# A change to a kernel

A Trainium2 kernel in raw Bass. Each change is traced through the code before it is run; then its result is given, and at the end why.

## The inputs

The reference program's inputs, by name, type and shape:

~~~text
x: float32 [16, 256, 256]
ctx_1024: float32 [16, 256, 256]
mask_BxS2_bk0: bool [16, 256]
L0_attn_ln1_w: float32 [256]
L0_attn_ln1_b: float32 [256]
L0_attn_q_w: float32 [256, 256]
L0_attn_q_b: float32 [256]
L0_attn_k_w: float32 [256, 256]
L0_attn_k_b: float32 [256]
L0_attn_v_w: float32 [256, 256]
L0_attn_v_b: float32 [256]
L0_attn_o_w: float32 [256, 256]
L0_attn_o_b: float32 [256]
L0_attn_ln2_w: float32 [256]
L0_attn_ln2_b: float32 [256]
L0_attn_fc_w: float32 [1024, 256]
L0_attn_fc_b: float32 [1024]
L0_attn_proj_w: float32 [256, 1024]
L0_attn_proj_b: float32 [256]
L0_xattn_Wq: float32 [256, 256]
L0_xattn_bq: float32 [256]
L0_xattn_Wk: float32 [256, 256]
L0_xattn_bk: float32 [256]
L0_xattn_Wv: float32 [256, 256]
L0_xattn_bv: float32 [256]
L0_xattn_Wo: float32 [256, 256]
L0_xattn_bo: float32 [256]
L0_ffn_ew: float32 [6, 3]
L0_ffn_act_w: float32 [6]
L0_ffn_We: float32 [20, 256, 256]
L0_ffn_be: float32 [20, 256]
L0_ffn_Wq: float32 [6, 256, 256]
L0_ffn_Wk: float32 [6, 256, 256]
L0_ffn_Wv: float32 [6, 256, 256]
L0_ffn_Wo: float32 [6, 256, 256]
L0_ffn_ln_g: float32 [256]
L0_ffn_ln_b: float32 [256]
L1_attn_Wq: float32 [256, 256]
L1_attn_Wv: float32 [256, 256]
L1_attn_q_norm_w: float32 [16, 16]
L1_attn_v_norm_w: float32 [16, 16]
L1_xattn_Wq: float32 [256, 256]
L1_xattn_bq: float32 [256]
L1_xattn_Wkv: float32 [512, 256]
L1_xattn_bkv: float32 [512]
L1_xattn_qn_w: float32 [16]
L1_xattn_qn_b: float32 [16]
L1_xattn_kn_w: float32 [16]
L1_xattn_kn_b: float32 [16]
L1_xattn_Wo: float32 [256, 256]
L1_xattn_bo: float32 [256]
L1_ffn_w_freq_real: float32 [256, 256]
L1_ffn_w_freq_imag: float32 [256, 256]
L1_ffn_bias: float32 [256]
~~~

## The kernel

This version passes the check below. Parts that the changes do not touch are left out, as marked.

~~~python
from contextlib import ExitStack
import numpy as np
import concourse.bass as bass
from concourse import mybir
F32 = mybir.dt.float32
BF16 = mybir.dt.bfloat16
U8 = mybir.dt.uint8
ALU = mybir.AluOpType
ACT = mybir.ActivationFunctionType
AX = mybir.AxisListType.X
P = 128
NB = 16
S = 256
D = 256
NS = 4
NC = D // P
NH = 16
DH = D // NH
FH = 8
NODES = 6
MAX_PREV = 5
WINDOW = 64
SPAN = P + WINDOW
MASKED = -1e30
EXP_SET = "natural_log_exp_and_others"
GELU_SET = "gelu_and_others"
def cell_plan():
    plan, first = [], 0
    for c in range(NODES):
        n = min(c + 1, MAX_PREV)
        plan.append(((first + n - 1, first, first + n // 2), (c - 1, c - n, c - n + n // 2)))
        first += n
    return plan
CELL = cell_plan()
W_LOADED = (["a_q", "a_k", "a_v", "a_o"] + [f"fc{j}" for j in range(4)] + [f"proj{j}" for j in range(4)]
# ... lines 36 to 38 left out
STREAMED = W_LOADED[:20]
RING = 4
W_GROUPS = {"c": (20, 32), "y": (32, 34)}
W_COMPUTED = [f"{n}{c}" for c in range(NODES) for n in ("cq", "ck", "cv")] + ["fourier"]
WSLOT = {n: RING + i for i, n in enumerate(W_LOADED[20:] + W_COMPUTED)}
USED_BY = {("a_qkv", 0): ("a_q",), ("a_qkv", 1): ("a_k",), ("a_qkv", 2): ("a_v",), ("a_o", 0): ("a_o",),
# ... lines 45 to 47 left out
W_SETUP = ["wr", "wi", "cos", "sin", "nsin"] + [f"{n}{c}" for c in range(NODES)
                                                for n in ("eqT", "ekT", "evT", "wq", "wk", "wv")]
NODE_LOADS = ("eqT", "wq", "ekT", "wk", "evT", "wv")
COLS = (["ln1_w", "ln1_b", "ln2_w", "ln2_b"] + [f"fc_b{j}" for j in range(4)] + ["x_bq", "x_bk", "x_bv"]
        + [f"{n}{c}" for c in range(NODES) for n in ("bq", "bk", "bv")]
        + ["r_vw", "r_qw", "y_qw", "y_qb", "y_kw", "y_kb", "y_bv"])
CSLOT = {n: i for i, n in enumerate(COLS)}
ROWS = ["a_qb", "a_kb", "a_vb", "a_ob", "proj_b", "x_bo", "ln_g", "ln_b", "y_bq", "y_bk", "y_bo", "f_b", "n5_b"]
FIRST_ROWS = 3
RSLOT = {n: i for i, n in enumerate(ROWS)}
SEEDS = (981929, 264616, 376881, 660340, 622402, 125658, 701981, 998496, 712956, 113630)
SLOTS = 10
X, CT, XT = 0, 1, 2
Z = 7
A_QKV, ELU, MIX, BIG1, BIG2 = (3, 4, 5), (6, 7), 6, (7, 8), (9, 2)
X1, Z2, HIDDEN = 4, 5, 6
X_K, X_V, X_Q = (3, 5), (6, 7), 8
HOME = {-1: XT, 0: 1, 1: 5, 2: 7, 3: 5, 4: XT, 5: 9}
C_K, C_V, C_Q = 3, 6, 8
SQUARES, R_Q, R_QT, R_V, STATE, R_OUT = (4, 7), 8, (4, 7), (6, 3), 8, 9
Y_K, Y_K_SQ, Y_KT, MASKS = 5, 7, (4, 7), 8
Y_Q, Y_Q_SQ, Y_QT, Y_V = 9, 5, (1, 5), (6, 3)
CTX = 9
NMT = {"x": 4, "c": 4, "y": 8}
OUT = 7
PIECES = 16
PH = NC * NH // PIECES
PT0 = NS * SLOTS
SETUP0 = (NS - 1) * SLOTS
SSLOT = {f"{n}{c}": SETUP0 + 6 * (c % 3) + j for c in range(NODES) for j, n in enumerate(NODE_LOADS)}
SSLOT.update({n: SETUP0 + j for j, n in enumerate(W_SETUP[:5] + ["arT", "aiT"])})
SWAP = [(lane + DH) % 32 for lane in range(32)]
BANKS, HALVES, LONG = 8, 2, 2
def quad(n):
    if n < 4:
        return "x", None, n // 2, n % 2
    if n < 16:
        return "c", (n - 4) // 2, (n - 4) % 2, None
    return "y", None, (n - 16) // 2, n % 2
def setup_steps():
    steps = []
    def do(engine, op, a, us, *needs, takes=(), frees=()):
        steps.append((engine, op, a, us, needs, takes, frees))
        return engine, op, a
    def folded(op, a, us, engine, out_us, *needs, also=()):
        p = do("PE", op, a, us, *needs, takes=("misc",))
        return do(engine, op, a, out_us, p, *also, frees=((p, 0),))
    w, node, cb, last, scale = {}, {}, [], {}, []
    def fold(c):
        node[c] = do("SP", "node", c, 4.8, *last.get(c - 3, ()))
        for j, n in enumerate("qkv"):
            folded("fold", (n, c), 1.8, "ACT" if j % 2 else "DVE", 0.6, node[c])
        cb.append(folded("cb", c, 4.8, "DVE", 0.2, node[c]))
        last[c] = tuple(("PE", "fold", (n, c)) for n in "qkv") + (("PE", "cb", c),)
# ... lines 102 to 118 left out
def entry_steps():
    steps = []
    def do(engine, op, a, us, *needs, takes=(), frees=()):
        steps.append((engine, op, a, us, needs, takes, frees))
        return engine, op, a
    def through(op, a, us, engine, out_us, *needs, also=()):
        p = do("PE", op, a, us, *needs, takes=("misc",))
        return do(engine, op, a, out_us, p, *also, frees=((p, 0),))
    def layer_norm(n, ready, *also):
        st = do("DVE", "ln_st", n, 1.0, ready)
        r = do("ACT", "ln_r", n, 0.42, st)
        return do("DVE", "ln_n", n, 0.66 if n != 5 else 1.7, r, *also)
# ... lines 131 to 166 left out
    x_v = through("x_v", 0, 1.75, "ACT", 0.56, clear)
    x_q = through("x_q", 0, 1.75, "ACT", 0.72, x_t)
    xb = do("POOL", "x+x_bo", 0, 1.25, x_t, ("DVE", "ob", 0))
    st_done, nm_done, part = {}, {}, {}
    def heads(n, q, k, v):
        kind, c, f, par = quad(n)
        b = do("PE", "s", n, 0.88 if kind != "x" else 1.4, q, k, *((nm_done[n - 2],) if n >= 2 else ()),
               takes=("score", "score"))
        maxed = [do("DVE", "s", (n, p), 1.13 if kind != "x" else 0.87, b, frees=((b, p),)) for p in range(2)]
        maxed = [do("DVE", "split", n, 0.36, *maxed)]
        b = do("PE", "nm", n, 0.2, *maxed, *((st_done[n - 2],) if n >= 2 else ()), takes=("misc",))
        nm_done[n] = b
        nm = do("ACT", "nm", n, 0.28, b, frees=((b, 0),))
        s = st_done[n] = do("PE", "st", n, 1.12 if kind != "x" else 1.6, nm,
                            *(("PE", "fold", (k, c)) for k in "qkv" for c in (4, 5)), ("PE", "cb", 4), ("PE", "cb", 5),
                            takes=("score", "kept", "half"))
        e = [do("ACT", "exp", (n, p), 0.91 if kind != "x" else 0.7, s, frees=((s, p),)) for p in range(2)]
        both = (do("DVE", "add", n, 1.2, *e),) if kind == "c" else ()
        pv = do("PE", "pv", n, 1.3 if kind == "c" else 0.9, *e, *both, v,
                frees=((s, 2),))
        if par == 0:
            part[n] = do("ACT", "part", n, 0.7, pv, frees=((s, "rest"),))
            return pv
        if par == 1:
            sums = do("DVE", "sums", n, 1.35, pv, part[n - 1], frees=((s, "rest"),))
            r = do("ACT", "norm", n, 0.75, sums, kept)
            return do("DVE", "norm", n, 0.34, r)
        r = do("ACT", "norm", n, 0.75, pv, kept)
        return do("DVE", "norm", n, 0.34, r, frees=((s, "rest"),))
# ... lines 196 to 201 left out
    def keys(c):
        ck[c] = through("ck", c, 1.75, "ACT", 0.72, node[CELL[c][1][1]], ("ACT", "fold", ("k", c)),
                        ("DVE", "cb", c), *((st_done[2 * c + 2], st_done[2 * c + 3]) if c else ()))
    def values(c):
        cv[c] = through("cv", c, 1.75, "ACT", 0.5, node[CELL[c][1][2]], ("DVE", "fold", ("v", c)),
                        *((("PE", "pv", 2 * c + 2), ("PE", "pv", 2 * c + 3)) if c else ()))
# ... lines 208 to 250 left out
        pv = do("PE", "rpv", f, 1.35, state, m0, m1, *((("PE", "rpv", f - 1),) if f else ()), frees=((p0, 0),))
# ... lines 252 to 275 left out
def program_plan():
# ... lines 277 to 279 left out
    after, left, freed_by = [[] for _ in steps], [0] * len(steps), [[] for _ in steps]
    for n, (_, _, _, _, needs, _, frees) in enumerate(steps):
# ... lines 282 to 295 left out
    def neighbours(left, u):
        return (u > 0 and left[u - 1]) + (u + 1 < BANKS and left[u + 1])
    def apart(e, i, n):
        return e != "PE" and any(j != "rest" and isinstance(held[i, m][j][1], tuple) and held[i, m][j][1][1] - held[i, m][j][1][0] > 1
                                 for m, j in freed_by[n])
    def pick(takes):
        bank_left, half_left, units = list(bank), list(half), []
        for kind in takes:
# ... lines 304 to 335 left out
            bank[u] = is_free
        else:
            bank[u] = is_free if kind == "ctx" else bank[u]
            long_held[0] += -1 if is_free else 1
    held = {}
    mode = ["full"]
    shift = {"s": "rows", "st": "rows", "rs": "rows", "nm": "columns", "pv": "columns", "ps": "columns", "rpv": "columns"}
    def kept_mode(n):
        return steps[n][0] != "PE" or shift.get(steps[n][1], "full") == mode[0]
    waiting, plan, idle, started, used = {}, {}, {}, {}, []
    for e in ("SP", "PE", "DVE", "ACT", "POOL"):
        waiting[e], plan[e], idle[e], started[e] = [], [], True, []
    events = [(0.0, 0, i, first) for i in range(NS - 1)] + [(0.0, 0, -1, n) for n in range(len(setup)) if not left[n]]
    while events:
# ... lines 350 to 406 left out
PLAN, STREAM = program_plan()
class Dry:
    def _self(self, *a, **k):
        return self
    matmul = transpose = activation = copy = preload_act_table_set = tensor_tensor = tensor_scalar = _self
    scalar_tensor_tensor = tensor_reduce = reciprocal = tensor_copy = bn_stats = bn_aggr = memset = _self
    affine_select = dma_start = stream_shuffle = wait_ge = then_inc = drain = _self
class Signal:
    def __init__(self, sem, step=1):
        self.sem, self.step, self.n = sem, step, 0
def build(nc, x, ctx_in, mask, w_all, w_setup, cols, rows, ew, act_w, out):
    ctx = ExitStack()
    with ctx:
        def sb(name, shape, dt=F32):
            return ctx.enter_context(nc.sbuf_tensor(name, shape, dt))
        def signal(name, step=1):
            return Signal(ctx.enter_context(nc.semaphore(name)), step)
        W = sb("weights", [P, RING + len(WSLOT), NC, D])
        work = sb("work", [P, NS * SLOTS + 8, NC * D])
        col = sb("col", [P, NC, len(COLS)])
        row = sb("row", [P, len(ROWS), D])
        ident = sb("ident", [P, P])
        ident_bf = sb("ident_bf", [P, P], BF16)
        band = sb("band", [P, NC, SPAN], BF16)
# ... lines 431 to 434 left out
        mine = sb("mine", [P, 4])
        em = sb("em", [P, 2])
        m16 = sb("m16", [P, 2])
        eps = sb("eps", [P, 3])
        ones = sb("ones", [P, P])
        ones_bf = sb("ones_bf", [P, P], BF16)
        ewb = sb("ewb", [P, 3 * NODES])
        ews = sb("ews", [P, NODES, 3])
        actb = sb("actb", [P, NODES])
        cb = sb("cb", [P, 3, NODES, NC])
        nb = sb("nb", [P, NODES, NC])
        xbk = sb("xbk", [P, 2, NC])
        xbq = sb("xbq", [P, NC])
# ... lines 448 to 454 left out
        banks = ctx.enter_context(nc.psum_tensor("banks", [P, BANKS, 512], F32))
        added = sb("added", [P, HALVES, 4, S])
        small = [dict(
            st=sb(f"st{s}", [P, NC, 6]), mv=sb(f"mv{s}", [P, NC, 2]), lnv=sb(f"lnv{s}", [P, NC]),
            rstd=sb(f"rstd{s}", [P, NC]), head=sb(f"head{s}", [P, 3, NC, NH]),
            nmx=sb(f"nmx{s}", [P, 2, NC, P]),
            kept=sb(f"kept{s}", [P, 3]), mrow8=sb(f"mrow8{s}", [P, S], U8),
        ) for s in range(NS)]
# ... lines 463 to 484 left out
        counted, home, half_of, before, streamed_to = {}, {}, {}, {}, {}
        def tell(sig, *key):
            sig.n += sig.step
            counted[key] = (sig.sem, sig.n)
            return sig.sem, sig.step
        def when(*key):
            return counted.get(key, (None, 1))
        def lead(u):
            return u[0] if isinstance(u, tuple) else u
        def unit(u):
            return [banks[:, b, :] for b in u] if isinstance(u, tuple) else banks[:, u, :]
        def at(*key):
            return unit(home.get(key, 0))
        def spans(*key):
            u = home.get(key, (0, 1))
            if u[1] == u[0] + 1:
                return [(0, 2, banks[:, u[0]:u[0] + 2, :])]
            return [(j, j + 1, banks[:, u[j]:u[j] + 1, :]) for j in range(2)]
        def freed(*key):
            return evicted[lead(home.get(key, 0))].sem, 1
        def wslot(name):
            return W[:, WSLOT[name] if name in WSLOT else streamed_to.get(name, 0), :, :]
        def wflat(name):
            return W[:, WSLOT[name], :, :].rearrange("p c n -> p (c n)")
        def sslot(name):
            return work[:, SSLOT[name], :].rearrange("p (c n) -> p c n", c=NC)
        def c_(name, c):
            return col[:, c, CSLOT[name]:CSLOT[name] + 1]
        def cpair(name):
            return col[:, :, CSLOT[name]]
        def r1(name):
            return row[:, RSLOT[name], :]
        def r_(name):
            return row[:, RSLOT[name], :].unsqueeze(1).broadcast_to([P, NC, D])
        def slot(s, i):
            return work[:, s * SLOTS + i, :].rearrange("p (c n) -> p c n", c=NC)
        def flat(s, i, n=1):
            return work[:, s * SLOTS + i:s * SLOTS + i + n, :].rearrange("p a n -> p (a n)")
        def by_head(s, i):
            return slot(s, i).rearrange("p c (h d) -> p (c h) d", d=DH)
        def parity(t, par):
            return t.rearrange("p c (j w d) -> p (c j) w d", w=2, d=DH)[:, :, par, :]
        def hstat(s, j):
            return small[s]["head"][:, j].rearrange("p c h -> p (c h)")
        def halves(t):
            return t[:, :].rearrange("p (c n) -> p c n", c=NC)
        def of_entry(dram, i):
            return dram[i].rearrange("(c p) n -> p c n", p=P)
        def pt(half, g, n=1):
            return work[:, PT0 + 4 * half + g:PT0 + 4 * half + g + n, :]
        def nmax(s, n, part=0):
            return small[s]["nmx"][:, n % 2].rearrange("p c (g r) -> p g c r", r=32)[:, :, :, part]
        def nmax_parts(s, n, c, g):
            return small[s]["nmx"].bitcast(BF16)[:, n % 2, c].rearrange("p (n h) -> p n h", h=2)[:, 32 * g:32 * g + 32, 1]
        def nmax_upper(s, n, part):
            return small[s]["nmx"].bitcast(BF16)[:, n % 2].rearrange("p c (g r h) -> p g c r h", r=32, h=2)[:, :, :, part, 1]
        def stored_nmax(s, n):
            return slot(s, NMT[quad(n)[0]])[:, n % 2, :].bitcast(BF16)[:, 0:S]
        def queries(kind, kc):
            return slice(kc * WINDOW, kc * WINDOW + SPAN) if kind == "x" else slice(0, S)
        def operands(s, n):
            kind, c, f, par = quad(n)
            if kind == "x":
                return slot(s, X_Q), slot(s, X_K[par]), slot(s, X_V[par])
            if kind == "c":
                return slot(s, C_Q), slot(s, C_K), slot(s, C_V)
            return slot(s, Y_QT[par]), slot(s, Y_KT[par]), slot(s, Y_V[par])
        def ctx_out(s, n):
            kind, c, f, par = quad(n)
            return slot(s, CTX)[:, f, :]
        def pair_sums(s, n):
            return slot(s, XT)[:, quad(n)[2], :]
        def mix_views(s, p):
            c, h = p // (PIECES // NC), (p % (PIECES // NC)) * PH
            q = slot(s, A_QKV[0])[:, c, :].rearrange("p (h d) -> p h d", d=DH)[:, h:h + PH, :]
            k = slot(s, A_QKV[1])[:, c, :].rearrange("p (h d) -> p h d", d=DH)
            v = slot(s, A_QKV[2])[:, c, :].rearrange("p (h d) -> p d h", d=DH)
            mix = slot(s, MIX)[:, c, :].rearrange("p (h g) -> p h g", g=NH)[:, h:h + PH, :]
            big1 = flat(s, BIG1[p % 2]).rearrange("p (h g d) -> p h g d", g=NH, d=DH)
            big2 = flat(s, BIG2[p % 2]).rearrange("p (h g d) -> p h g d", g=NH, d=DH)
            return q, k, v, mix, big1, big2
        LN = {1: (X, Z, 0), 2: (X1, Z2, 0), 3: (X, X, 0), 4: (X, X, 0), 5: (HOME[5], HOME[5], 1),
              6: (X, X, 0), 7: (X, X, 0), 8: (X, X, 0), 9: (X, OUT, 0)}
        LN_READY = {1: ("x",), 2: ("a_o",), 3: ("down",), 4: ("x_o",), 5: ("node", 5), 6: ("ln_n", 5),
                    7: ("r_o",), 8: ("y_o",), 9: ("f",)}
        FOURIER = (("arT", (("wr", "cos"), ("wi", "sin")), 1.0), ("aiT", (("wi", "cos"), ("wr", "nsin")), 1.0),
                   ("fourier", (("arT", "cos"), ("aiT", "nsin")), 1.0 / D))
        def tensor(e):
# ... lines 573 to 575 left out
            def once(*key):
                if key not in met:
                    met.add(key)
                    e.wait_ge(*when(*key))
            def arrived(*names):
                for w in names:
                    e.wait_ge(*when("streamed", w, i))
                    streamed_to[w] = STREAM[w, i][0]
            uses, holder, halves_used, picked = [0] * BANKS, [None] * BANKS, [None] * HALVES, []
            def take(kind, *key):
                u = picked.pop(0)
                taken = u if kind == "score" else (u,)
                for earlier in sorted({holder[b] for b in taken if holder[b]}):
                    e.wait_ge(evicted[earlier[0]].sem, earlier[1])
                first = lead(u)
                uses[first] += 1
                for b in taken:
                    holder[b] = (first, uses[first])
                counted[key], home[key] = (evicted[first].sem, uses[first]), u
                return unit(u)
            def book(i, n):
                half = picked.pop(0)
                half_of[i, n], before[i, n] = half, halves_used[half]
                halves_used[half] = (i, n)
            def transposes(b, src):
                for f in range(NC):
                    for c in range(NC):
                        ins = e.transpose(b[:, f * 256 + c * P:f * 256 + c * P + P],
                                          src[:, c, f * P:f * P + P], ident[:, :])
                return ins
            def tokens(b, w, xin, start=True, stop=True, closed=True):
                for m in range(NC):
                    for k in range(NC):
                        ins = e.matmul(b[:, m * 256:m * 256 + 256], xin[:, k, m * P:m * P + P],
                                       wslot(w)[:, k, :], start=(k == 0 and (m == 0 or closed)) if start else False,
                                       stop=(k == NC - 1 and (m == NC - 1 or closed)) if stop else False)
                return ins
            def features(b, w, xin, start=True, stop=True, closed=True):
                for m in range(NC):
                    for k in range(NC):
                        ins = e.matmul(b[:, m * 256:m * 256 + 256], wslot(w)[:, k, m * P:m * P + P],
                                       xin[:, k, :], start=(k == 0 and (m == 0 or closed)) if start else False,
                                       stop=(k == NC - 1 and (m == NC - 1 or closed)) if stop else False)
                return ins
            def banded(b, count):
                for j in range(count):
                    e.matmul(b[j // 2][j % 2].rearrange("p (c n) -> p c n", c=NC)[:, :, 0:SPAN], ident_bf[:, :],
                             band[:, :, :], start=True, stop=False)
            def product(b, pairs):
                for m in range(NC):
                    k = 0
                    for left, right in pairs:
                        for kc in range(NC):
                            ins = e.matmul(b[:, m * 256:m * 256 + 256], sslot(left)[:, kc, m * P:m * P + P],
                                           sslot(right)[:, kc, :], start=(k == 0), stop=(k == NC * len(pairs) - 1))
                            k += 1
                return ins
            for i, op, a, units in PLAN["PE"]:
# ... lines 634 to 739 left out
                elif op == "s":
# ... lines 741 to 746 left out
                        e.wait_ge(*when("y_q_t", i))
                        e.wait_ge(*when("y_k_t", 1, i))
                    elif kind == "c":
                        e.wait_ge(*when("cq", c, i))
                        e.wait_ge(*when("ck", c, i))
                    b = [take("score", "max", a, 0, i), take("score", "max", a, 1, i)]
                    if kind == "x":
                        banded(b, 4)
                    for cc in range(NC):
                        kk = queries(kind, cc)
                        for g in range(4):
                            ins = e.matmul(b[g // 2][g % 2][:, cc * 256:cc * 256 + kk.stop - kk.start],
                                           q[32 * g:32 * g + 32, f, cc * P:cc * P + P],
                                           k[32 * g:32 * g + 32, f, kk], start=(kind != "x"),
                                           stop=(kind != "x" or cc == NC - 1), tile_position=(32 * g, 0))
                            if cc == NC - 1 and g == 1:
                                ins.then_inc(*tell(pe[s], "s mm", a, 0, i))
                    ins.then_inc(*tell(pe[s], "s mm", a, 1, i))
                elif op == "nm":
                    e.wait_ge(*when("split", a, i))
                    b = take("misc", "nm", a, i)
                    for c in range(NC):
                        for g in range(4):
                            ins = e.matmul(b[32 * g:32 * g + 32, c * P:c * P + P], nmax_parts(s, a, c, g), ident_bf[:, :],
                                           start=True, stop=True, tile_position=(0, 32 * g))
                    ins.then_inc(*tell(pe[s], "nm mm", a, i))
                elif op == "st":
                    kind, c, f, par = quad(a)
                    q, k, v = operands(s, a)
                    b = [take("score", "exp", a, 0, i), take("score", "exp", a, 1, i)]
                    book(i, a)
                    if kind == "x":
                        banded(b, 4)
                    e.wait_ge(*when("nm", a, i))
                    for kc in range(NC):
                        qq = queries(kind, kc)
                        o = slice(kc * 256, kc * 256 + qq.stop - qq.start)
                        for g in range(4):
                            e.matmul(b[g // 2][g % 2][:, o], k[32 * g:32 * g + 32, f, kc * P:kc * P + P],
                                     q[32 * g:32 * g + 32, f, qq], start=(kind != "x"), stop=False,
                                     tile_position=(32 * g, 0))
                        for g in range(4):
                            ins = e.matmul(b[g // 2][g % 2][:, o], ones_bf[32 * g:32 * g + 3, :],
                                           stored_nmax(s, a)[32 * g:32 * g + 3, qq], start=False,
                                           stop=(kind != "x" or kc == NC - 1), tile_position=(32 * g, 0))
                            if kc == NC - 1 and g == 1:
                                ins.then_inc(*tell(pe[s], "st mm", a, 0, i))
                    ins.then_inc(*tell(pe[s], "st mm", a, 1, i))
                elif op == "pv":
                    kind, c, f, par = quad(a)
                    q, k, v = operands(s, a)
                    e.wait_ge(*when("exp", a, 0, i))
                    e.wait_ge(*when("exp", a, 1, i))
                    if kind == "c":
                        e.wait_ge(*when("cv", c, i))
                    else:
                        e.wait_ge(*when(f"{kind}_v", i))
                    picked[:] = [home["exp", a, 1, i][0]]
                    b = take("ctx", "norm", a, i)
                    half = half_of[i, a]
                    for kc in range(NC):
                        for g in range(4):
                            left, right = v[:, kc, 128 * f + 32 * g:128 * f + 32 * g + 32], pt(half, g)[:, 0, :]
                            qq = queries(kind, kc)
                            cut = SPAN if kind == "x" and kc else qq.stop
                            for lo, hi in ((qq.start, cut), (cut, qq.stop))[:1 + (cut < qq.stop)]:
                                ins = e.matmul(b[32 * g:32 * g + 32, lo:hi], left,
                                               right[:, kc * 256 + lo - qq.start:kc * 256 + hi - qq.start],
                                               start=(kc == 0), stop=(kind != "c" and kc == NC - 1 and hi == qq.stop),
                                               tile_position=(0, 32 * g))
                    if kind == "c":
                        e.wait_ge(*when("added", a, i))
                        for g in range(4):
                            ins = e.matmul(b[32 * g:32 * g + 32, S:2 * S], ones[:, 0:32], added[:, half, g, :],
                                           start=False, stop=True, tile_position=(0, 32 * g))
                    ins.then_inc(*tell(pe[s], "pv mm", a, i))
                elif op == "x_o":
                    e.wait_ge(*when("weighed", 1, i))
# ... lines 825 to 845 left out
                elif op == "eq":
                    nq = CELL[a][1][0]
                    e.wait_ge(*when("exp", 5 + 2 * a, 1, i))
                    once("scaled", a)
                    (features if a < NODES - 1 else tokens)(take("ctx", "node", a, i), f"eq{a}", slot(s, HOME[nq]),
                                                            stop=False, closed=False)
                elif op == "co":
                    e.wait_ge(*when("norm", 4 + 2 * a, i))
                    e.wait_ge(*when("norm", 5 + 2 * a, i))
                    (features if a < NODES - 1 else tokens)(at("node", a, i), f"co{a}", slot(s, CTX), start=False,
                                                            closed=False).then_inc(*tell(pe[s], "node mm", a, i))
                elif op == "r_t":
                    e.wait_ge(*when("ln_n", 6, i))
# ... lines 859 to 950 left out
        def vector(e):
# ... lines 952 to 978 left out
            def once(*key):
                if key not in met:
                    met.add(key)
                    e.wait_ge(*when(*key))
            for i, op, a, _ in PLAN["DVE"]:
# ... lines 984 to 1072 left out
                elif op == "elu":
                    e.wait_ge(*when("elu exp", a, i))
                    e.wait_ge(*when("elu max", a, i))
                    e.scalar_tensor_tensor(flat(s, A_QKV[a]), flat(s, ELU[a]), 1.0, flat(s, A_QKV[a]), ALU.min,
                                           ALU.add).then_inc(*tell(vec[s], "elu", a, i))
# ... lines 1078 to 1106 left out
                elif op == "s":
                    n, p = a
                    kind, c, f, par = quad(n)
                    e.wait_ge(*when("s mm", n, p, i))
                    if n >= 2 and p == 0:
                        e.wait_ge(*when("nm mm", n - 2, i))
                    w = SPAN if kind == "x" else S
                    for j, end, b in spans("max", n, p, i):
                        ins = e.tensor_reduce(nmax(s, n)[:, 2 * p + j:2 * p + end, :],
                                              b.rearrange("p j (c n) -> p j c n", c=NC)[:, :, :, 0:w], AX, ALU.max, negate=True)
                    ins.then_inc(*freed("max", n, p, i))
                elif op == "split":
                    for p in range(2):
                        e.wait_ge(*when("max", a, p, i))
                    e.tensor_tensor(nmax(s, a, 1), nmax(s, a, 0), nmax_upper(s, a, 0), ALU.subtract).then_inc(
                        *tell(vec[s], "lower bits", a, i))
# ... lines 1123 to 1125 left out
                elif op == "add":
                    for p in range(2):
                        e.wait_ge(*when("exp", a, p, i))
                    if before.get((i, a)):
                        ii, nn = before[i, a]
                        e.wait_ge(*(when("pv mm", nn, ii) if not isinstance(nn, str) else when("rpv mm", int(nn[1]), ii)))
                    half = half_of.get((i, a), 0)
                    e.tensor_tensor(added[:, half], pt(half, 0, 4)[:, :, 0:S], pt(half, 0, 4)[:, :, S:2 * S], ALU.add).then_inc(
                        *tell(vec[s], "added", a, i))
                elif op == "norm":
# ... lines 1136 to 1144 left out
                elif op == "sums":
                    e.wait_ge(*when("pv mm", a, i))
                    e.wait_ge(*when("norm", a - 1, i))
                    odd, total, out = at("norm", a, i)[:, 0:S], pair_sums(s, a), ctx_out(s, a)
# ... lines 1149 to 1152 left out
                    e.wait_ge(*when("sums", a, i))
                    e.stream_shuffle(total, total, SWAP).then_inc(*tell(vec[s], "swapped", a, i))
                elif op == "co" and a == NODES - 1:
                    e.wait_ge(*when("node mm", a, i))
# ... lines 1157 to 1225 left out
        def scalar(e):
            table = [None]
            def use(name):
                if table[0] != name:
                    e.preload_act_table_set(name)
                    table[0] = name
# ... lines 1232 to 1235 left out
            def once(*key):
                if key not in met:
                    met.add(key)
                    e.wait_ge(*when(*key))
            def affine(src, dst, w, bias):
                for c in range(NC):
                    ins = e.activation(dst[:, c, :], halves(src)[:, c, :], ACT.Identity,
                                       scale=w(c) if w else 1.0, bias=bias(c) if bias else 0.0)
                return ins
            def rstd(s, var, lnv, out_, e_, scale, *key):
                use(EXP_SET)
                e.activation(lnv, var, ACT.Ln, bias=eps[:, e_:e_ + 1], scale=scale).then_inc(
                    *tell(act[s], "log variance", *key))
                e.wait_ge(*when("log variance", *key))
                return e.activation(out_, lnv, ACT.Exp, scale=-0.5)
            for i, op, a, _ in PLAN["ACT"]:
# ... lines 1252 to 1359 left out
                elif op in ("cq", "ck"):
                    e.wait_ge(*when(f"{op} mm", a, i))
                    once("cb", a)
                    if op == "ck" and a:
                        e.wait_ge(*when("st mm", 2 * a + 2, 1, i))
                        e.wait_ge(*when("st mm", 2 * a + 3, 1, i))
                    dst = slot(s, C_Q if op == "cq" else C_K)
                    affine(at(op, a, i), dst, None, lambda c: cb[:, "qk".index(op[1]), a, c:c + 1]).then_inc(
                        *freed(op, a, i))
                elif op == "cv":
                    e.wait_ge(*when("cv mm", a, i))
                    if a:
                        e.wait_ge(*when("pv mm", 2 * a + 2, i))
                        e.wait_ge(*when("pv mm", 2 * a + 3, i))
                    e.activation(flat(s, C_V), at("cv", a, i)[:, :], ACT.Copy).then_inc(*freed("cv", a, i))
                elif op == "co" and a < NODES - 1:
# ... lines 1376 to 1397 left out
                elif op == "rpv":
                    e.wait_ge(*when("rpv mm", a, i))
                    e.activation(slot(s, R_OUT)[:, a, :], at("rout", a, i)[:, 0:S], ACT.Copy, scale=c_("r_vw", a)).then_inc(
                        *freed("rout", a, i))
                elif op in ("y_k", "y_q"):
# ... lines 1403 to 1418 left out
        def gpsimd(e):
            e.memset(ident[:, :], 0.0)
            e.memset(ident_bf[:, :], 0.0)
            e.memset(band[:, :, :], 0.0)
            e.memset(causal[:, :], 1.0)
            e.memset(same_head[:, :], 1.0)
            e.memset(ones[:, :], 1.0)
            e.memset(ones_bf[:, :], 1.0)
            e.memset(mark[:, :, :], 0.0)
            e.memset(blocks[:, :, :], 1.0)
            for s in range(NS):
                e.memset(small[s]["nmx"][:, :, :, :], 0.0)
            e.memset(eps[:, 0:1], 1e-5)
            e.memset(eps[:, 1:2], 1e-6)
            e.memset(eps[:, 2:3], 1e-8).then_inc(*tell(setup_pool, "filled"))
# ... lines 1434 to 1447 left out
            e.affine_select(out=blocks[:, :, :], in_=blocks[:, :, :], compare_op=ALU.is_ge, fill=0.0,
                            base=0, pattern=[[-DH, 4], [-64, 2]], channel_multiplier=1).then_inc(
                *tell(setup_pool, "selected once"))
            e.wait_ge(*when("selected once"))
# ... lines 1452 to 1455 left out
            e.affine_select(out=blocks[:, :, :], in_=blocks[:, :, :], compare_op=ALU.is_ge, fill=0.0,
                            base=DH - 1, pattern=[[DH, 4], [64, 2]], channel_multiplier=-1).then_inc(
                *tell(setup_pool, "selected"))
            e.wait_ge(*when("vectors"))
            met = set()
            def once(*key):
                if key not in met:
                    met.add(key)
                    e.wait_ge(*when(*key))
            for i, op, a, _ in PLAN["POOL"]:
# ... lines 1466 to 1471 left out
                elif op == "elu":
                    e.wait_ge(*when("elu exp", a, i))
                    e.tensor_scalar(flat(s, A_QKV[a]), flat(s, A_QKV[a]), 0.0, None, ALU.max).then_inc(
                        *tell(pool[s], "elu max", a, i))
                elif op == "mix1":
# ... lines 1477 to 1482 left out
                    e.tensor_tensor(big1, q.unsqueeze(2).broadcast_to([P, PH, NH, DH]),
                                    k.unsqueeze(1).broadcast_to([P, PH, NH, DH]), ALU.mult).then_inc(
                        *tell(pool[s], "mix products", a, i))
                elif op == "mix2":
# ... lines 1487 to 1489 left out
                        e.wait_ge(*when("a_qkv", 2, i))
                    else:
                        e.wait_ge(*when("mix sum", a - 2, i))
                    e.tensor_tensor(big2, mix.unsqueeze(2).broadcast_to([P, PH, DH, NH]),
                                    v.unsqueeze(1).broadcast_to([P, PH, DH, NH]), ALU.mult).then_inc(
                        *tell(pool[s], "mix values", a, i))
                elif op == "x+a_ob":
                    e.wait_ge(*when("mixed", i))
                    once("rows")
                    e.tensor_tensor(slot(s, X1), slot(s, X), r_("a_ob"), ALU.add).then_inc(
                        *tell(pool[s], "x+a_ob", i))
                elif op == "x+x1":
                    e.wait_ge(*when("a_o", i))
# ... lines 1503 to 1507 left out
                elif op == "clear":
                    e.wait_ge(*when("down mm", 1, i))
                    e.memset(flat(s, X_V[0]), 1.0)
                    e.memset(flat(s, X_V[1]), 1.0).then_inc(*tell(pool[s], "cleared", i))
                elif op == "fill":
                    e.wait_ge(*when("rpv mm", 0, i))
                    e.wait_ge(*when("rpv mm", 1, i))
                    e.memset(flat(s, Y_V[0]), 1.0)
                    e.memset(flat(s, Y_V[1]), 1.0).then_inc(*tell(pool[s], "filled", i))
                elif op == "clear2":
                    e.wait_ge(*when("pv mm", 14, i))
                    e.wait_ge(*when("pv mm", 15, i))
                    e.memset(flat(s, R_V[0]), 0.0)
                    e.memset(flat(s, R_V[1]), 0.0).then_inc(*tell(pool[s], "cleared again", i))
                elif op in ("x+x_bo", "x+ln_b", "x+y_bo", "x+f_b"):
                    e.wait_ge(*{"x+x_bo": when("x_t mm", i), "x+ln_b": when("node mm", -1, i),
                                "x+y_bo": when("y_t mm", i), "x+f_b": when("f_t mm", i)}[op])
                    if op == "x+x_bo":
                        once("ob")
                    e.tensor_tensor(slot(s, X), slot(s, X), r_(op[2:]), ALU.add).then_inc(*tell(pool[s], op, i))
        def sync(e):
            def operand(name, sig, *key):
                e.dma_start(sslot(name), w_setup[W_SETUP.index(name)].rearrange("(c p) n -> p c n", p=P)).then_inc(
                    *tell(sig, *key))
            def used_by(w, i):
                if i < 0:
                    return ("ob mm",)
                if w in ("a_q", "a_k", "a_v"):
                    return "a_qkv mm", ("a_q", "a_k", "a_v").index(w), i
                if w in ("r_q", "r_v"):
                    return "r_qv mm", ("r_q", "r_v").index(w), i
                if w[:2] == "fc":
                    return "fc mm", int(w[2]), i
                if w[:4] == "proj":
                    return "down mm", int(w[4]) // 2, i
                return f"{w} mm", i
# ... lines 1544 to 1610 left out
def kernel(**inputs):
# ... lines 1612 to 1621 left out
    col = {"ln1_w": a["L0_attn_ln1_w"], "ln1_b": a["L0_attn_ln1_b"], "ln2_w": a["L0_attn_ln2_w"],
           "ln2_b": a["L0_attn_ln2_b"], "x_bq": a["L0_xattn_bq"], "x_bk": a["L0_xattn_bk"], "x_bv": a["L0_xattn_bv"],
           "r_vw": a["L1_attn_v_norm_w"].reshape(D), "r_qw": a["L1_attn_q_norm_w"].reshape(D), "y_qw": np.tile(a["L1_xattn_qn_w"], NH),
           "y_qb": np.tile(a["L1_xattn_qn_b"], NH), "y_kw": np.tile(a["L1_xattn_kn_w"], NH),
           "y_kb": np.tile(a["L1_xattn_kn_b"], NH), "y_bv": bkv[D:]}
# ... lines 1627 to 1636 left out
    row = {"a_qb": a["L0_attn_q_b"], "a_kb": a["L0_attn_k_b"], "a_vb": a["L0_attn_v_b"], "a_ob": a["L0_attn_o_b"],
           "proj_b": a["L0_attn_proj_b"], "x_bo": a["L0_xattn_bo"], "ln_g": a["L0_ffn_ln_g"], "ln_b": a["L0_ffn_ln_b"],
           "y_bq": a["L1_xattn_bq"], "y_bk": bkv[:D],
           "y_bo": a["L1_xattn_bo"], "f_b": a["L1_ffn_bias"],
           "n5_b": be[CELL[NODES - 1][0][0]]}
# ... lines 1642 to 1649 left out
    for name, v in arrays.items():
        v = np.ascontiguousarray(v)
        given[f"in_{name}"] = v
        args.append(nc.dram_tensor(f"in_{name}", v.shape, mybir.dt.from_np(v.dtype), kind="ExternalInput").ap())
    args.append(nc.dram_tensor("out_0", (NB, S, D), F32, kind="ExternalOutput").ap())
# ... lines 1655 to 1658 left out
~~~

## The check

Each version is built for the chip and then run in the instruction-level simulator with its race detector on. The run must end, and the outputs must be finite and agree with the reference within bounds. A version can fail by a data race, a semaphore race, a deadlock, NaN or inf, wrong values, a read of memory that it has not written, or a refusal by the build. The simulator fills memory that was never written with NaN and refuses most reads of bytes that still belong to an earlier tile. The race detector takes semaphore waits and drains, with what follows from them, as order. Queue order serves between TensorE's matmuls and transposes, except in the row-tile case below; on another engine it does not order a compute instruction's write after an earlier compute instruction's read, whatever the distance. It also counts as data races, when nothing orders them, two engines on one PSUM bank and 32-partition quadrant, reads included; two matmuls from different row tiles of one tiling mode into one bank and quadrant; and two Pool instructions in which different Q7 cores both read or both write the same 16 partitions, the cores being counted from each operand's start partition. A wait on an engine's compute instruction covers its earlier compute instructions. Most reads of SBUF or PSUM bytes last written under another tensor's name are refused, padding included.

## Change 1, to the kernel above

~~~diff
--- before.py
+++ after.py
@@ -170,18 +170,20 @@
     st_done, nm_done, part = {}, {}, {}
     def heads(n, q, k, v):
         kind, c, f, par = quad(n)
-        b = do("PE", "s", n, 0.88 if kind != "x" else 1.4, q, k, *((nm_done[n - 2],) if n >= 2 else ()),
+        b = do("PE", "s", n, 0.88, q, k, *((nm_done[n - 2],) if n >= 2 else ()),
                takes=("score", "score"))
-        maxed = [do("DVE", "s", (n, p), 1.13 if kind != "x" else 0.87, b, frees=((b, p),)) for p in range(2)]
+        maxed = [do("DVE", "s", (n, p), 1.13, b, frees=((b, p),)) for p in range(2)]
         maxed = [do("DVE", "split", n, 0.36, *maxed)]
-        b = do("PE", "nm", n, 0.2, *maxed, *((st_done[n - 2],) if n >= 2 else ()), takes=("misc",))
+        b = do("PE", "nm", n, 0.16, *maxed, *((st_done[n - 2],) if n >= 2 else ()), takes=("misc",))
         nm_done[n] = b
         nm = do("ACT", "nm", n, 0.28, b, frees=((b, 0),))
-        s = st_done[n] = do("PE", "st", n, 1.12 if kind != "x" else 1.6, nm,
+        s = st_done[n] = do("PE", "st", n, 1.12 if kind != "x" else 1.0, nm,
                             *(("PE", "fold", (k, c)) for k in "qkv" for c in (4, 5)), ("PE", "cb", 4), ("PE", "cb", 5),
                             takes=("score", "kept", "half"))
         e = [do("ACT", "exp", (n, p), 0.91 if kind != "x" else 0.7, s, frees=((s, p),)) for p in range(2)]
         both = (do("DVE", "add", n, 1.2, *e),) if kind == "c" else ()
+        if kind == "x":
+            e = [do("POOL", "band", (n, p), 1.0, e[p]) for p in range(2)]
         pv = do("PE", "pv", n, 1.3 if kind == "c" else 0.9, *e, *both, v,
                 frees=((s, 2),))
         if par == 0:
@@ -339,7 +341,7 @@
             long_held[0] += -1 if is_free else 1
     held = {}
     mode = ["full"]
-    shift = {"s": "rows", "st": "rows", "rs": "rows", "nm": "columns", "pv": "columns", "ps": "columns", "rpv": "columns"}
+    shift = {"s": "rows", "st": "rows", "rs": "rows", "pv": "columns", "ps": "columns", "rpv": "columns"}
     def kept_mode(n):
         return steps[n][0] != "PE" or shift.get(steps[n][1], "full") == mode[0]
     waiting, plan, idle, started, used = {}, {}, {}, {}, []
@@ -410,7 +412,7 @@
         return self
     matmul = transpose = activation = copy = preload_act_table_set = tensor_tensor = tensor_scalar = _self
     scalar_tensor_tensor = tensor_reduce = reciprocal = tensor_copy = bn_stats = bn_aggr = memset = _self
-    affine_select = dma_start = stream_shuffle = wait_ge = then_inc = drain = _self
+    tensor_tensor_reduce = affine_select = dma_start = stream_shuffle = wait_ge = then_inc = drain = _self
 class Signal:
     def __init__(self, sem, step=1):
         self.sem, self.step, self.n = sem, step, 0
@@ -438,6 +440,7 @@
         eps = sb("eps", [P, 3])
         ones = sb("ones", [P, P])
         ones_bf = sb("ones_bf", [P, P], BF16)
+        minus_bf = sb("minus_bf", [P, P], BF16)
         ewb = sb("ewb", [P, 3 * NODES])
         ews = sb("ews", [P, NODES, 3])
         actb = sb("actb", [P, NODES])
@@ -534,8 +537,8 @@
             return work[:, PT0 + 4 * half + g:PT0 + 4 * half + g + n, :]
         def nmax(s, n, part=0):
             return small[s]["nmx"][:, n % 2].rearrange("p c (g r) -> p g c r", r=32)[:, :, :, part]
-        def nmax_parts(s, n, c, g):
-            return small[s]["nmx"].bitcast(BF16)[:, n % 2, c].rearrange("p (n h) -> p n h", h=2)[:, 32 * g:32 * g + 32, 1]
+        def nmax_parts(s, n, c):
+            return small[s]["nmx"].bitcast(BF16)[:, n % 2, c].rearrange("p (n h) -> p n h", h=2)[:, :, 1]
         def nmax_upper(s, n, part):
             return small[s]["nmx"].bitcast(BF16)[:, n % 2].rearrange("p c (g r h) -> p g c r h", r=32, h=2)[:, :, :, part, 1]
         def stored_nmax(s, n):
@@ -617,10 +620,6 @@
                                        xin[:, k, :], start=(k == 0 and (m == 0 or closed)) if start else False,
                                        stop=(k == NC - 1 and (m == NC - 1 or closed)) if stop else False)
                 return ins
-            def banded(b, count):
-                for j in range(count):
-                    e.matmul(b[j // 2][j % 2].rearrange("p (c n) -> p c n", c=NC)[:, :, 0:SPAN], ident_bf[:, :],
-                             band[:, :, :], start=True, stop=False)
             def product(b, pairs):
                 for m in range(NC):
                     k = 0
@@ -750,15 +749,12 @@
                         e.wait_ge(*when("cq", c, i))
                         e.wait_ge(*when("ck", c, i))
                     b = [take("score", "max", a, 0, i), take("score", "max", a, 1, i)]
-                    if kind == "x":
-                        banded(b, 4)
                     for cc in range(NC):
                         kk = queries(kind, cc)
                         for g in range(4):
                             ins = e.matmul(b[g // 2][g % 2][:, cc * 256:cc * 256 + kk.stop - kk.start],
                                            q[32 * g:32 * g + 32, f, cc * P:cc * P + P],
-                                           k[32 * g:32 * g + 32, f, kk], start=(kind != "x"),
-                                           stop=(kind != "x" or cc == NC - 1), tile_position=(32 * g, 0))
+                                           k[32 * g:32 * g + 32, f, kk], start=True, stop=True, tile_position=(32 * g, 0))
                             if cc == NC - 1 and g == 1:
                                 ins.then_inc(*tell(pe[s], "s mm", a, 0, i))
                     ins.then_inc(*tell(pe[s], "s mm", a, 1, i))
@@ -766,30 +762,34 @@
                     e.wait_ge(*when("split", a, i))
                     b = take("misc", "nm", a, i)
                     for c in range(NC):
-                        for g in range(4):
-                            ins = e.matmul(b[32 * g:32 * g + 32, c * P:c * P + P], nmax_parts(s, a, c, g), ident_bf[:, :],
-                                           start=True, stop=True, tile_position=(0, 32 * g))
+                        ins = e.matmul(b[:, c * P:c * P + P], nmax_parts(s, a, c), ident_bf[:, :], start=True, stop=True)
                     ins.then_inc(*tell(pe[s], "nm mm", a, i))
                 elif op == "st":
                     kind, c, f, par = quad(a)
                     q, k, v = operands(s, a)
                     b = [take("score", "exp", a, 0, i), take("score", "exp", a, 1, i)]
                     book(i, a)
-                    if kind == "x":
-                        banded(b, 4)
                     e.wait_ge(*when("nm", a, i))
                     for kc in range(NC):
                         qq = queries(kind, kc)
                         o = slice(kc * 256, kc * 256 + qq.stop - qq.start)
                         for g in range(4):
                             e.matmul(b[g // 2][g % 2][:, o], k[32 * g:32 * g + 32, f, kc * P:kc * P + P],
-                                     q[32 * g:32 * g + 32, f, qq], start=(kind != "x"), stop=False,
+                                     q[32 * g:32 * g + 32, f, qq], start=(kc == 0), stop=False,
                                      tile_position=(32 * g, 0))
+                        if kind == "x":
+                            for g in range(4):
+                                ins = e.matmul(b[g // 2][g % 2][:, o], minus_bf[32 * g:32 * g + 3, :],
+                                               stored_nmax(s, a)[32 * g:32 * g + 3, qq], start=False,
+                                               stop=(kc == NC - 1), tile_position=(32 * g, 0))
+                                if kc == NC - 1 and g == 1:
+                                    ins.then_inc(*tell(pe[s], "st mm", a, 0, i))
+                    if kind != "x":
                         for g in range(4):
-                            ins = e.matmul(b[g // 2][g % 2][:, o], ones_bf[32 * g:32 * g + 3, :],
-                                           stored_nmax(s, a)[32 * g:32 * g + 3, qq], start=False,
-                                           stop=(kind != "x" or kc == NC - 1), tile_position=(32 * g, 0))
-                            if kc == NC - 1 and g == 1:
+                            ins = e.matmul(b[g // 2][g % 2].rearrange("p (c n) -> p c n", c=NC), ones_bf[32 * g:32 * g + 3, :],
+                                           stored_nmax(s, a)[32 * g:32 * g + 3, :].unsqueeze(1).broadcast_to([3, NC, S]),
+                                           start=False, stop=True, tile_position=(32 * g, 0))
+                            if g == 1:
                                 ins.then_inc(*tell(pe[s], "st mm", a, 0, i))
                     ins.then_inc(*tell(pe[s], "st mm", a, 1, i))
                 elif op == "pv":
@@ -805,6 +805,9 @@
                     b = take("ctx", "norm", a, i)
                     half = half_of[i, a]
                     for kc in range(NC):
+                        if kind == "x" and kc == 0:
+                            e.wait_ge(*when("band", a, 0, i))
+                            e.wait_ge(*when("band", a, 1, i))
                         for g in range(4):
                             left, right = v[:, kc, 128 * f + 32 * g:128 * f + 32 * g + 32], pt(half, g)[:, 0, :]
                             qq = queries(kind, kc)
@@ -1111,6 +1114,15 @@
                     if n >= 2 and p == 0:
                         e.wait_ge(*when("nm mm", n - 2, i))
                     w = SPAN if kind == "x" else S
+                    if kind == "x":
+                        for j in range(2):
+                            b = at("max", n, p, i)[j]
+                            for c in range(NC):
+                                ins = e.tensor_tensor_reduce(out=b[:, c * 256:c * 256 + SPAN], in0=b[:, c * 256:c * 256 + SPAN], in1=band[:, c, :],
+                                                             scale=1.0, scalar=3 * MASKED, op0=ALU.add, op1=ALU.max,
+                                                             accum_out=small[s]["nmx"][:, n % 2, c, 32 * (2 * p + j):32 * (2 * p + j) + 1])
+                        ins.then_inc(*freed("max", n, p, i))
+                        continue
                     for j, end, b in spans("max", n, p, i):
                         ins = e.tensor_reduce(nmax(s, n)[:, 2 * p + j:2 * p + end, :],
                                               b.rearrange("p j (c n) -> p j c n", c=NC)[:, :, :, 0:w], AX, ALU.max, negate=True)
@@ -1424,6 +1436,7 @@
             e.memset(same_head[:, :], 1.0)
             e.memset(ones[:, :], 1.0)
             e.memset(ones_bf[:, :], 1.0)
+            e.memset(minus_bf[:, :], -1.0)
             e.memset(mark[:, :, :], 0.0)
             e.memset(blocks[:, :, :], 1.0)
             for s in range(NS):
@@ -1493,6 +1506,16 @@
                     e.tensor_tensor(big2, mix.unsqueeze(2).broadcast_to([P, PH, DH, NH]),
                                     v.unsqueeze(1).broadcast_to([P, PH, DH, NH]), ALU.mult).then_inc(
                         *tell(pool[s], "mix values", a, i))
+                elif op == "band":
+                    n, p = a
+                    e.wait_ge(*when("exp", n, p, i))
+                    both = pt(half_of.get((i, n), 0), 2 * p, 2)
+                    for lo, hi, base, sign in ((0, WINDOW, WINDOW, 1), (WINDOW, SPAN, 0, -1), (256, 256 + P, 0, 1),
+                                               (256 + P, 256 + SPAN, 0, -1)):
+                        part = both[:, :, lo:hi]
+                        ins = e.affine_select(out=part, in_=part, compare_op=ALU.is_ge, fill=0.0, base=base,
+                                              pattern=[[0, 2], [sign, hi - lo]], channel_multiplier=-sign)
+                    ins.then_inc(*tell(pool[s], "band", n, p, i))
                 elif op == "x+a_ob":
                     e.wait_ge(*when("mixed", i))
                     once("rows")
~~~

### Trace

1. Hunks in order.
 - `heads`: costs change. Kind "x" gains two `("POOL","band",(n,p))` steps between exp and pv.
 - `shift`: "nm" leaves the column-tile mode.
 - `Dry`: gains `tensor_tensor_reduce`.
 - `minus_bf`: [128,128] bf16, 256 bytes per partition.
 - `nmax_parts`: returns all 128 columns of a block.
 - `banded`: removed, with its calls in "s" and "st".
 - "s": `start=True, stop=True` for all kinds.
 - "nm": one full matmul per `c` instead of four column tiles.
 - "st": new start flags. x uses `minus_bf`; other kinds use one 512-column bias matmul.
 - "pv": two band waits for x.
 - DVE "s": x adds the band and takes the maximum in PSUM.
 - Pool: a memset of `minus_bf`, and a `band` op of four `affine_select`s on `pt`.

2. Plan. Band needs `e[p]`, and pv needs both bands. The emitted waits match: Pool has `e.wait_ge(*when("exp", n, p, i))`, PE has `when("band", a, 0, i)` and `when("band", a, 1, i)`. Band waits on nothing else, so these steps add no wait that the planner does not know. For c and y, `e` stays the exp pair.

3. "s" matmuls, x, cc=0: g=0..3 write columns 0:192 of four separate banks. cc=1 writes columns 256:448 of the same banks, each from the same row tile. Does the second `start=True` damage the first result? It clears bits over the bank, not data, as the Trainium skill's PSUM page says, and nothing accumulates there afterwards. Row tiles never share a bank within the op, and reuse goes through the `evicted` wait in `take`.

4. DVE "s". `when("s mm", n, p, i)` precedes it. For p=0 that increment sits on cc=1, g=1, so both banks of the pair are written while PE continues only in the other pair. There are four instructions per p: j=0,1 and c=0,1. `in0` is PSUM fp32, `in1=band[:, c, :]` is SBUF bf16 of 192 columns, and `out` is fp32 over the same PSUM columns. One PSUM input and a 4-byte PSUM write satisfy the PSUM page. `accum_out` is column 32*(2p+j): 0 and 32 for p=0, 64 and 96 for p=1, exactly the `nmax` part-0 columns.

5. Who orders those writes? For n >= 2, `nmx[n%2]` was last read by nm of n-2, and p=0 waits `nm mm` n-2, which followed that split. PSUM is released by one `freed("max", n, p, i)` on the last instruction, which covers the earlier three. Split waits on both `max` keys. One increment per p matches the single increment of the replaced branch, so evicted counts do not drift.

6. Band is now read by DVE. Its Pool writers after the printed memset are in left-out parts. `banded` contained no wait, so the removal takes none away; PE formerly read band, and its surviving waits order those writes. DVE reaches band through `s mm`, issued after them, so the order carries over.

7. `at("max", n, p, i)[j]` needs a tuple home. `take("score", ...)` supplies it. If a dry pass ran vector before tensor, the default 0 would give a single bank and `[j]` would index its partition. `spans` has the default `(0, 1)`; this new read does not. The pass order is in left-out lines of sync/build and remains unresolved.

8. Sign. The old reduction had `negate=True`; the new one stores +max for x. Split subtracts a bf16 upper part and is linear, so sign does not matter there. st multiplies by `minus_bf` (-1), giving s - max. For c and y the negated maximum and `ones_bf` remain. The seed `3 * MASKED` lies below any masked score, about -1e30, and every row has unmasked keys.

9. "nm". The stationary [128,128] is the upper bf16 halves, the moving operand is `ident_bf`, and the output is 128 partitions by 128 columns, c=0 then c=1. Row 32g+r receives column 32g+r, as the four tiles did. Unused columns are zero by the `nmx` memset. The mode entry agrees with a full-array matmul.

10. "st" bits. For c/y, kc=0 start clears the bank and writes columns 0:256. kc=1 with start False finds its columns' bits clear, overwrites 256:512 and sets them. The bias matmul then adds over 512 columns, exactly one bank; its moving operand is [3,2,256] and its output [128,2,256]. Had kc=1 kept start=True, columns 0:256 would have been overwritten by the bias; `start=(kc == 0)` prevents that. For x, kc=0 writes 0:192 and subtracts, then kc=1 overwrites 256:448 and subtracts. Row tile g stays in bank g throughout.

11. "st" signals. x increments `st mm` 0 at kc=1, g=1 and the final one after g=3. Others increment at g=1 of the bias loop. Two tells per quad, in the same order as before.

12. exp without a mask. Keys outside the window may exceed the row's banded maximum, so exp can exceed 1. Infinity needs a gap near 88; no printed line bounds scores so, but layer-normed inputs make it unlikely. `affine_select` replaces rather than multiplies, so large values do not survive.

13. Band geometry, partition p.
 - Columns 0:64: 64+x-p>=0, key<=query+64.
 - Columns 64:192: p-x>=0 with query=64+x, query<=key+64.
 - 256:384: key=128+p, query=64+x, x-p>=0, again key<=query+64.
 - 384:448: p-x>=0 with query=192+x, query<=key+64.
 The missing bound holds trivially in each interval. Gap columns 192:256 and 448:512 are untouched, and pv reads none. An inclusive window agrees with SPAN=192; the band's own construction is left out.

14. Band hazards. `pt(half, 2*p, 2)` gives slots 2p and 2p+1, two per p. The regions are disjoint and all start at partition 0, so every Q7 core keeps its own 16 partitions. pt is SBUF fp32. PE waits for both bands before the first pv matmul, so denominators and values see masked data. A later user of that half waits for pv in `add`'s pattern; the exp counterpart is left out, but a pv wait covers band too.

15. `minus_bf` is memset before the increment "filled" on Pool. PE reads `ones_bf`, memset one line earlier, under the same completion. Growth is 256 bytes; left-out buffers prevent a space total.

16. Forecast. Accumulation, masks, signs and waits all close. The riskiest new access is the in-place DVE PSUM write with `accum_out` into `nmx`, closed by `when("s mm", n, p, i)`, the `nm mm` n-2 wait and `freed("max", n, p, i)`. What remains is the builder's acceptance of `tensor_tensor_reduce`, on which the Trainium skill does not say, and the dry-pass order. A pass is expected.

Verdict before the run: it passes the check (chance of passing: 71 in 100).

### Result

The version passed the check.

## Why change 1 passed

A near version failed with a data race:

~~~text
RaceCondition: Single-core race (core 0)
WRITE(masked) without proper synchronization with prior op WRITE(masked) which is DVE instruction #187, but this WRITE is only synchronized with DVE instructions through #185.
Prior Instruction I-26430 : DVE TENSOR_TENSOR_REDUCE_ADD_MAX wait:S[s_product0]>=18 out=[dt.bfloat16@masked_set:[[192, 128], [1, 192]], dt.float32@nmx0_set:[[512, 128], [1, 1]]] in=[dt.float32@banks_set:[[4096, 128], [1, 192]], dt.bfloat16@band_set:[[384, 128], [1, 192]], -3000000000000000300000000000000, 1] isa_opcode=174 verify=True op_name=TENSOR_TENSOR_REDUCE_ADD_MAX rd1_en=True subdim=0 shape=CustomDveShape.TTSS imm2=0.0 row=1 perf_max=0 stateful=False 
[cut]
~~~

From that version to this one (the hunks that bear on the fault; 6 others are left out):

~~~diff
--- before.py
+++ after.py
@@ -442,5 +442,4 @@
         ones_bf = sb("ones_bf", [P, P], BF16)
         minus_bf = sb("minus_bf", [P, P], BF16)
-        masked = sb("masked", [P, SPAN], BF16)
         ewb = sb("ewb", [P, 3 * NODES])
         ews = sb("ews", [P, NODES, 3])
@@ -1122,5 +1119,5 @@
                             b = at("max", n, p, i)[j]
                             for c in range(NC):
-                                ins = e.tensor_tensor_reduce(out=masked[:, :], in0=b[:, c * 256:c * 256 + SPAN], in1=band[:, c, :],
+                                ins = e.tensor_tensor_reduce(out=b[:, c * 256:c * 256 + SPAN], in0=b[:, c * 256:c * 256 + SPAN], in1=band[:, c, :],
                                                              scale=1.0, scalar=3 * MASKED, op0=ALU.add, op1=ALU.max,
                                                              accum_out=small[s]["nmx"][:, n % 2, c, 32 * (2 * p + j):32 * (2 * p + j) + 1])
~~~

The easiest place to break was the elementwise output that `tensor_tensor_reduce` must write beside its maximum. This version sends it in place: `out=b[:, c * 256:c * 256 + SPAN]`, with `in0` the same columns. Each of the four instructions of one `p` therefore writes its own range: j picks the bank, c picks columns 0:192 or 256:448. The next writer of those columns is a later matmul, which `take` holds behind the `evicted` count that `freed("max", n, p, i)` raises. The `accum_out` columns differ too.

The near version wrote `out=masked[:, :]`, one [128,192] bf16 buffer shared by every such instruction. Consecutive ones had no wait between them, so the same bytes were written twice unordered. The message says this: the later WRITE of `masked` is "only synchronized with DVE instructions through #185", while the prior writer is #187. The deciding rule, from the message, is that DVE queue order alone does not order two writes of one buffer. The cut message does not show the later instruction; likely it is a following `tensor_tensor_reduce`, since only that call writes `masked`.

On a chip. No chip run of this version is shown, and a pass in the simulator leaves that open.

The trace in hindsight. The forecast was right. Step 4 decided it by listing the four outputs with their own PSUM columns, and step 5 tied their release to `freed`; neither asked whether consecutive DVE instructions write the same bytes, the risk the near version shows. Step 14 says "every Q7 core keeps its own 16 partitions", which holds, as `both` starts at partition 0. The result settles two open doubts: the builder accepts `tensor_tensor_reduce`, and `at("max", n, p, i)[j]` in step 7 does not break the build. Steps 6, 7 and 14 rested partly on left-out lines; step 12 guessed that scores stay small, which the run supports only for the test's inputs.

To carry over. When a Vector instruction gains an elementwise output that nobody reads, check that back-to-back instructions do not write it to one shared buffer without a wait; disjoint ranges with a guarded reuse closed it here.
